# Hand-off of normalised rows from VectorE to the TensorE transposes in four groups, and a closed form for the first squared norm

A Trainium2 kernel in raw Bass, reviewed for correctness before it was run.

## The reference

~~~python
import numpy as np
import jax
import jax.numpy as jnp
def _softmax(x, axis=-1):
    return jax.nn.softmax(x, axis=axis)
def _gelu(x):
    return jax.nn.gelu(x, approximate=True)
def _silu(x):
    return jax.nn.silu(x)
def _sigmoid(x):
    return jax.nn.sigmoid(x)
def _layernorm(x, axis=-1, eps=1e-05):
    m = jnp.mean(x, axis=axis, keepdims=True)
    v = jnp.var(x, axis=axis, keepdims=True)
    return (x - m) / jnp.sqrt(v + eps)
def _scatter_add(tgt, idx, src, axis=0):
    return tgt.at[idx].add(src)
def _segment_sum(src, seg, n):
    return jax.ops.segment_sum(src, seg, n)
kernel_name = 'mk_adj_ffn_d2_adj_r2_713ed9'
def setup_inputs(seed: int=0):
    np.random.seed(seed)
    _w = jnp.asarray
    def _rec_inputs():
        import jax
        import jax.numpy as jnp
        _gk = jax.random.key(seed)
        x = -0.0005207 + 1.001 * jax.random.normal(jax.random.fold_in(_gk, 1), (2048, 128), jnp.float32)
        _a = jax.random.bernoulli(jax.random.fold_in(_gk, 2), 0.00195312, (2048, 2048))
        _a = jnp.logical_or(_a, jnp.swapaxes(_a, -1, -2))
        _a = jnp.logical_or(_a, jnp.eye(2048, dtype=bool))
        adj = _a.astype(jnp.int32)
        return (x, adj)
    x, adj = _rec_inputs()
    def _L0_gnn_setup():
        import jax, jax.numpy as jnp
        import numpy as np
        MIN_NORM = 1e-15
        EPS = 1e-07
        MASK_FILL = -9000000000000000.0
        def logmap0(x, c):
            K = 1.0 / c
            sqrtK = K ** 0.5
            y = x[:, 1:]
            y_norm = jnp.clip(jnp.linalg.norm(y, axis=-1, keepdims=True), MIN_NORM)
            theta = jnp.clip(x[:, :1] / sqrtK, 1.0 + EPS)
            res = sqrtK * jnp.arccosh(theta) * y / y_norm
            return jnp.concatenate([jnp.zeros_like(x[:, :1]), res], axis=1)
        def proj(x, c):
            K = 1.0 / c
            y = x[:, 1:]
            x0 = jnp.sqrt(K + jnp.sum(y * y, axis=-1, keepdims=True))
            return jnp.concatenate([x0, y], axis=1)
        def expmap0(u, c):
            K = 1.0 / c
            sqrtK = K ** 0.5
            x = u[:, 1:]
            x_norm = jnp.clip(jnp.linalg.norm(x, axis=-1, keepdims=True), MIN_NORM)
            theta = x_norm / sqrtK
            res = jnp.concatenate([sqrtK * jnp.cosh(theta), sqrtK * jnp.sinh(theta) * x / x_norm], axis=1)
            return proj(res, c)
        key = jax.random.key(seed)
        k1, k2, k3, k4, k5 = jax.random.split(key, 5)
        N, D_in, D_out = (4096, 128, 128)
        x = jax.random.normal(k1, (N, D_in), dtype=jnp.float32)
        adj = jax.random.randint(k2, (N, N), 0, 2, dtype=jnp.int32)
        W_gcn = jax.random.normal(k3, (D_in - 1, D_out - 1), dtype=jnp.float32)
        std_w = 1.414 * (2.0 / (D_out + D_out)) ** 0.5
        W_att = jax.random.normal(k4, (D_out, D_out), dtype=jnp.float32) * std_w
        std_a = 1.414 * (2.0 / (2 * D_out + 1)) ** 0.5
        a_att = jax.random.normal(k5, (2 * D_out, 1), dtype=jnp.float32) * std_a
        return {'x': x, 'adj': adj, 'k': 1, 'W_gcn': W_gcn, 'W_att': W_att, 'a_att': a_att}
    _L0_gnn_all = _L0_gnn_setup()
    _L0_gnn_in = {k: v for k, v in _L0_gnn_all.items() if k in ('W_gcn', 'W_att', 'a_att')}
    del _L0_gnn_all
    def _L0_ffn_setup():
        import jax, jax.numpy as jnp
        import numpy as np
        EPS = 1e-08
        key = jax.random.key(seed)
        kx, kw, kb = jax.random.split(key, 3)
        B, S, K, N = (64, 2048, 128, 128)
        x = jax.random.normal(kx, (B, S, K), dtype=jnp.float32)
        bound_w = np.sqrt(6.0 / K) / np.sqrt(1.0 + 5.0)
        weight = jax.random.uniform(kw, (N, K), dtype=jnp.float32, minval=-bound_w, maxval=bound_w)
        bound_b = 1.0 / np.sqrt(K)
        bias = jax.random.uniform(kb, (N,), dtype=jnp.float32, minval=-bound_b, maxval=bound_b)
        return {'x': x, 'weight': weight, 'bias': bias}
    _L0_ffn_all = _L0_ffn_setup()
    _L0_ffn_in = {k: v for k, v in _L0_ffn_all.items() if k in ('weight', 'bias')}
    del _L0_ffn_all
    def _L1_gnn_setup():
        import jax, jax.numpy as jnp
        import numpy as np
        ALPHA = 0.2
        NEG_INF = -9000000000000000.0
        key = jax.random.key(seed)
        k1, k2, k3, k4 = jax.random.split(key, 4)
        N, F_in, F_out = (4096, 128, 128)
        x = jax.random.normal(k1, (N, F_in), dtype=jnp.float32)
        adj = jax.random.randint(k2, (N, N), 0, 2, dtype=jnp.int32)
        W = jax.random.normal(k3, (F_in, F_out), dtype=jnp.float32) * (1.0 / np.sqrt(F_in))
        a = jax.random.normal(k4, (2 * F_out, 1), dtype=jnp.float32) * 0.05
        return {'x': x, 'adj': adj, 'W': W, 'a': a}
    _L1_gnn_all = _L1_gnn_setup()
    _L1_gnn_in = {k: v for k, v in _L1_gnn_all.items() if k in ('W', 'a')}
    del _L1_gnn_all
    def _L1_ffn_setup():
        import jax, jax.numpy as jnp
        import numpy as np
        DIM = 128
        HEADS = 8
        NUM_KEYS = 128
        NUM_KV = NUM_KEYS ** 2
        PK_TOPK = 16
        FINAL_TOPK = 16
        DIM_KEY = DIM // 2
        P = 2
        def _pk(x, Wq_pk, pk_keys):
            b, n, _ = x.shape
            q = (x @ Wq_pk).reshape(b, n, P, HEADS, DIM_KEY).transpose(2, 0, 1, 3, 4)
            sim = jnp.einsum('pbnhd,pkhd->pbnhk', q, pk_keys)
            scores, idx = jax.lax.top_k(sim, PK_TOPK)
            idx0 = idx[0]
            idx1 = idx[1] * NUM_KEYS
            index = (idx0[..., :, None] + idx1[..., None, :]).reshape(b, n, HEADS, PK_TOPK * PK_TOPK)
            score = (scores[0][..., :, None] + scores[1][..., None, :]).reshape(b, n, HEADS, PK_TOPK * PK_TOPK)
            final_scores, pk_idx = jax.lax.top_k(score, FINAL_TOPK)
            final_indices = jnp.take_along_axis(index, pk_idx, axis=-1)
            final_scores = jax.nn.softmax(final_scores, axis=-1)
            return (final_scores, final_indices)
        key = jax.random.key(seed)
        ks = jax.random.split(key, 7)
        b, n = (2, 512)
        std = 0.02
        x = jax.random.normal(ks[0], (b, n, DIM), dtype=jnp.float32)
        Wq_pk = jax.random.normal(ks[1], (DIM, P * HEADS * DIM_KEY), dtype=jnp.float32) * std
        pk_keys = jax.random.normal(ks[2], (P, NUM_KEYS, HEADS, DIM_KEY), dtype=jnp.float32) * std
        Wq = jax.random.normal(ks[3], (DIM, HEADS * DIM), dtype=jnp.float32) * std
        keys_table = jax.random.normal(ks[4], (NUM_KV * HEADS, DIM), dtype=jnp.float32) * std
        values_table = jax.random.normal(ks[5], (NUM_KV * HEADS, DIM), dtype=jnp.float32) * std
        Wo = jax.random.normal(ks[6], (DIM * HEADS, DIM), dtype=jnp.float32) * std
        return {'x': x, 'Wq_pk': Wq_pk, 'pk_keys': pk_keys, 'Wq': Wq, 'keys_table': keys_table, 'values_table': values_table, 'Wo': Wo}
    _L1_ffn_all = _L1_ffn_setup()
    _L1_ffn_in = {k: v for k, v in _L1_ffn_all.items() if k in ('Wq_pk', 'pk_keys', 'Wq', 'keys_table', 'values_table', 'Wo')}
    del _L1_ffn_all
    return {'x': x, 'adj': adj, 'L0_gnn_W_gcn': _L0_gnn_in['W_gcn'], 'L0_gnn_W_att': _L0_gnn_in['W_att'], 'L0_gnn_a_att': _L0_gnn_in['a_att'], 'L0_ffn_weight': _L0_ffn_in['weight'], 'L0_ffn_bias': _L0_ffn_in['bias'], 'L1_gnn_W': _L1_gnn_in['W'], 'L1_gnn_a': _L1_gnn_in['a'], 'L1_ffn_Wq_pk': _L1_ffn_in['Wq_pk'], 'L1_ffn_pk_keys': _L1_ffn_in['pk_keys'], 'L1_ffn_Wq': _L1_ffn_in['Wq'], 'L1_ffn_keys_table': _L1_ffn_in['keys_table'], 'L1_ffn_values_table': _L1_ffn_in['values_table'], 'L1_ffn_Wo': _L1_ffn_in['Wo']}
def reference(x, adj, L0_gnn_W_gcn, L0_gnn_W_att, L0_gnn_a_att, L0_ffn_weight, L0_ffn_bias, L1_gnn_W, L1_gnn_a, L1_ffn_Wq_pk, L1_ffn_pk_keys, L1_ffn_Wq, L1_ffn_keys_table, L1_ffn_values_table, L1_ffn_Wo):
    import jax
    import jax.numpy as jnp
    def _L0_gnn_ref(x, adj, k, W_gcn, W_att, a_att):
        import jax, jax.numpy as jnp
        import numpy as np
        MIN_NORM = 1e-15
        EPS = 1e-07
        MASK_FILL = -9000000000000000.0
        def logmap0(x, c):
            K = 1.0 / c
            sqrtK = K ** 0.5
            y = x[:, 1:]
            y_norm = jnp.clip(jnp.linalg.norm(y, axis=-1, keepdims=True), MIN_NORM)
            theta = jnp.clip(x[:, :1] / sqrtK, 1.0 + EPS)
            res = sqrtK * jnp.arccosh(theta) * y / y_norm
            return jnp.concatenate([jnp.zeros_like(x[:, :1]), res], axis=1)
        def proj(x, c):
            K = 1.0 / c
            y = x[:, 1:]
            x0 = jnp.sqrt(K + jnp.sum(y * y, axis=-1, keepdims=True))
            return jnp.concatenate([x0, y], axis=1)
        def expmap0(u, c):
            K = 1.0 / c
            sqrtK = K ** 0.5
            x = u[:, 1:]
            x_norm = jnp.clip(jnp.linalg.norm(x, axis=-1, keepdims=True), MIN_NORM)
            theta = x_norm / sqrtK
            res = jnp.concatenate([sqrtK * jnp.cosh(theta), sqrtK * jnp.sinh(theta) * x / x_norm], axis=1)
            return proj(res, c)
        c = float(k)
        N = x.shape[0]
        logx = logmap0(x, c)
        Wx = logx[:, 1:] @ W_gcn
        tmp = jnp.concatenate([jnp.zeros((N, 1), x.dtype), Wx], axis=1)
        fun7 = proj(expmap0(tmp, c), c)
        h_in = logmap0(fun7, c)
        h = h_in @ W_att
        F_ = h.shape[1]
        e = h @ a_att[:F_] + (h @ a_att[F_:]).T
        att = jnp.where(adj > 0, e, MASK_FILL)
        att = jax.nn.softmax(att, axis=1)
        h_prime = att @ h
        emb = jax.nn.elu(h_prime)
        emb = proj(emb, c)
        out = expmap0(jax.nn.sigmoid(logmap0(emb, c)), c)
        return out
    def _L0_ffn_ref(x, weight, bias):
        import jax, jax.numpy as jnp
        import numpy as np
        EPS = 1e-08
        orig_shape = x.shape
        K = weight.shape[1]
        xf = x.reshape(-1, K)
        log_x = jnp.log(jnp.abs(xf) + EPS)
        x_sign = jnp.sign(xf)
        log_w = jnp.log(jnp.abs(weight) + EPS)
        w_sign = jnp.sign(weight)
        mx = jnp.max(log_x, axis=-1, keepdims=True)
        mw = jnp.max(log_w, axis=-1, keepdims=True)
        acc = jnp.einsum('mk,nk->mn', jnp.exp(log_x - mx), jnp.exp(log_w - mw))
        log_out = jnp.log(acc) + mx + mw.T
        out_sign = jnp.sign(jnp.einsum('mk,nk->mn', x_sign, w_sign))
        out = out_sign * jnp.exp(log_out) + bias
        return out.reshape(orig_shape[:-1] + (weight.shape[0],))
    def _L1_gnn_ref(x, adj, W, a):
        import jax, jax.numpy as jnp
        import numpy as np
        ALPHA = 0.2
        NEG_INF = -9000000000000000.0
        h = x @ W
        F_out = h.shape[1]
        a1 = a[:F_out, 0]
        a2 = a[F_out:, 0]
        s1 = h @ a1
        s2 = h @ a2
        e = jax.nn.leaky_relu(s1[:, None] + s2[None, :], negative_slope=ALPHA)
        scores = jnp.where(adj > 0, e, NEG_INF)
        attention = jax.nn.softmax(scores, axis=1)
        h_prime = attention @ h
        return jax.nn.elu(h_prime)
    def _L1_ffn_ref(x, Wq_pk, pk_keys, Wq, keys_table, values_table, Wo):
        import jax, jax.numpy as jnp
        import numpy as np
        DIM = 128
        HEADS = 8
        NUM_KEYS = 128
        NUM_KV = NUM_KEYS ** 2
        PK_TOPK = 16
        FINAL_TOPK = 16
        DIM_KEY = DIM // 2
        P = 2
        def _pk(x, Wq_pk, pk_keys):
            b, n, _ = x.shape
            q = (x @ Wq_pk).reshape(b, n, P, HEADS, DIM_KEY).transpose(2, 0, 1, 3, 4)
            sim = jnp.einsum('pbnhd,pkhd->pbnhk', q, pk_keys)
            scores, idx = jax.lax.top_k(sim, PK_TOPK)
            idx0 = idx[0]
            idx1 = idx[1] * NUM_KEYS
            index = (idx0[..., :, None] + idx1[..., None, :]).reshape(b, n, HEADS, PK_TOPK * PK_TOPK)
            score = (scores[0][..., :, None] + scores[1][..., None, :]).reshape(b, n, HEADS, PK_TOPK * PK_TOPK)
            final_scores, pk_idx = jax.lax.top_k(score, FINAL_TOPK)
            final_indices = jnp.take_along_axis(index, pk_idx, axis=-1)
            final_scores = jax.nn.softmax(final_scores, axis=-1)
            return (final_scores, final_indices)
        b, n, d = x.shape
        q = (x @ Wq).reshape(b, n, HEADS, DIM) * DIM ** (-0.5)
        kv_scores, indices = _pk(x, Wq_pk, pk_keys)
        offsets = jnp.arange(HEADS, dtype=indices.dtype) * NUM_KV
        ind = indices + offsets[None, None, :, None]
        k = jnp.einsum('bnhk,bnhkd->bnhd', kv_scores, keys_table[ind])
        v = jnp.einsum('bnhk,bnhkd->bnhd', kv_scores, values_table[ind])
        sim = jnp.einsum('bihd,bjhd->bhij', q, k)
        neg = -jnp.finfo(sim.dtype).max
        causal = jnp.tril(jnp.ones((n, n), dtype=bool))
        sim = jnp.where(causal, sim, neg)
        attn = jax.nn.softmax(sim, axis=-1)
        out = jnp.einsum('bhij,bjhd->bhid', attn, v)
        out = out.transpose(0, 2, 1, 3).reshape(b, n, HEADS * DIM)
        return out @ Wo
    x = x + _L0_gnn_ref(_layernorm(x, axis=-1), adj, 1, L0_gnn_W_gcn, L0_gnn_W_att, L0_gnn_a_att)
    x = x + _L0_ffn_ref(_layernorm(x, axis=-1)[None], L0_ffn_weight, L0_ffn_bias)[0]
    x = x + _L1_gnn_ref(_layernorm(x, axis=-1), adj, L1_gnn_W, L1_gnn_a)
    x = x + _L1_ffn_ref(_layernorm(x, axis=-1)[None], L1_ffn_Wq_pk, L1_ffn_pk_keys, L1_ffn_Wq, L1_ffn_keys_table, L1_ffn_values_table, L1_ffn_Wo)[0]
    return x
_drawn_inputs = setup_inputs
def setup_inputs(seed=0):
    import zlib
    import numpy as np
    out = dict(_drawn_inputs(seed))
    spreads = {}
    factors = {'L0_ffn_bias': 21.429,
     'L1_gnn_a': 64.0,
     'L1_ffn_Wq_pk': 41.873,
     'L1_ffn_pk_keys': 36.533,
     'L1_ffn_Wq': 64.0,
     'L1_ffn_keys_table': 64.0,
     'L1_ffn_values_table': 42.526,
     'L1_ffn_Wo': 38.18}
    for name, (base, spread) in spreads.items():
        noise = np.random.default_rng([zlib.crc32(name.encode()), seed]).standard_normal(out[name].shape)
        drawn = base * np.exp(spread * noise) if base else spread * noise
        out[name] = jnp.asarray(drawn.astype(out[name].dtype))
    for name, factor in factors.items():
        out[name] = (out[name] * factor).astype(out[name].dtype)
    return out
~~~

## The kernel before

This version passed the check below.

Parts that the change does not touch are left out, as marked.

~~~python
from contextlib import ExitStack
import concourse.bass as bass
from concourse import mybir
F32 = mybir.dt.float32
BF16 = mybir.dt.bfloat16
I32 = mybir.dt.int32
U32 = mybir.dt.uint32
ALU = mybir.AluOpType
ACT = mybir.ActivationFunctionType
X = mybir.AxisListType.X
P = 128
N = 2048
T = N // P
D = 128
G = 4
GT = T // G
GC = N // G
HEADS = 8
NKEY = 128
TOPK = 16
DK = D // 2
NKV = NKEY * NKEY
QSCALE = float(D) ** -0.5
LN_EPS = 1e-5
MASK_FILL = -9e15
CAUSAL_FILL = -1e30
LOWEST = -3.0e38
ARC_MIN = 1.0 + 1e-7
MIN_NORM = 1e-15
LNS_EPS = 1e-8
ALPHA = 0.2
RING = 4
ROW_SLOTS = (3, 6)
OUT_BANKS = (0, 1, 5, 6)
TURN_BANKS = (2, 3, 4)
STAIRS = [(0, 1, 16), (1, 1, 8), (2, 2, 5), (4, 4, 3), (8, 8, 1)]
NCAND = sum(n * w for _, n, w in STAIRS)
# ... lines 38 to 43 left out
def build(nc, x_d, adj_d, wg_d, watt_d, aatt_d, wffn_d, bffn_d, wgat_d, agat_d, wpkq_d, pkk_d, table_d, wo_d, out_d):
    with ExitStack() as ctx:
        def sb(name, shape, dt=F32):
            return ctx.enter_context(nc.sbuf_tensor(name, shape, dt))
        def sem(name):
            return ctx.enter_context(nc.semaphore(name))
        ps = ctx.enter_context(nc.psum_tensor("ps", [P, 8, 512], F32))
# ... lines 51 to 128 left out
        to_act, from_act = sem("to_act"), sem("from_act")
        rows_ready, tr_full, tr_sb = sem("rows_ready"), sem("tr_full"), sem("tr_sb")
        mm_full, mm_read, prep_sb = sem("mm_full"), sem("mm_read"), sem("prep_sb")
        abs_ready, sgn_ready, sgn_full, sgn_sb = sem("abs_ready"), sem("sgn_ready"), sem("sgn_full"), sem("sgn_sb")
# ... lines 133 to 148 left out
        def _(sp):
            sp.dma_start(xs[:, :, :], x_d.rearrange("(t p) d -> p t d", p=P)).then_inc(in_x, 16)
            for t in range(T):
                if t >= 3:
# ... lines 153 to 169 left out
            o = out_d.rearrange("(t p) d -> p t d", p=P)
            sp.dma_start(o[:, 0:T - 3, :], xs[:, 0:T - 3, :]).then_inc(out_done, 16)
            sp.wait_ge(out_ready, 2)
            sp.dma_start(o[:, T - 3:T, :], xs[:, T - 3:T, :]).then_inc(out_done, 16)
            sp.wait_ge(out_done, 32)
        @block.gpsimd
        def _(pool):
# ... lines 177 to 186 left out
            nc.gpsimd.iota(iota[:, :], pattern=[[1, NCAND]], base=0, channel_multiplier=0,
                           allow_small_or_imprecise_dtypes=True).then_inc(const_pool, 1)
            pool.wait_ge(const_pool, 7)
            nc.gpsimd.memset(ones[:, :], 1.0).then_inc(const_ok, 1)
            def gather(t):
                pool.wait_ge(rows_full, 1)
                pool.sem_inc(rows_full, -1)
                pool.wait_ge(slot_free, 1)
                pool.sem_inc(slot_free, -1)
                for k in range(TOPK):
                    nc.gpsimd.indirect_dma_start(
                        ring[:, t % RING, k, :], None, table_d,
                        bass.IndirectOffsetOnAxis(ap=rows[:, t % RING, k:k + 1], axis=0),
                    ).then_inc(gathered[t % RING], 16)
            with pool.Fori(0, HEADS):
                for t in range(T):
                    gather(t)
        @block.vector
        def _(dve):
            v = nc.vector
            c = Count()
            S = [sc[:, i, :] for i in range(24)]
            def bc(a, w):
                return a.unsqueeze(2).to_broadcast([P, T, w])
            def ask():
                dve.wait_ge(from_act, 1)
                dve.sem_inc(from_act, -1)
            def layernorm():
                dve.wait_ge(dve_done, c.n)
                for t in range(T):
                    v.bn_stats(stats[:, t, :], xs[:, t, :]).then_inc(dve_done, c.one())
                dve.wait_ge(dve_done, c.n)
                for t in range(T):
                    v.bn_aggr(mv[:, t, :], stats[:, t, :]).then_inc(dve_done, c.one())
                dve.wait_ge(dve_done, c.n)
                v.tensor_scalar(S[0], mv[:, :, 1], LN_EPS, None, ALU.add).then_inc(to_act, 1)
                ask()
                v.reciprocal(S[2], S[1]).then_inc(dve_done, c.one())
                dve.wait_ge(dve_done, c.n)
                v.tensor_tensor(S[1], S[0], S[2], ALU.mult).then_inc(dve_done, c.one())
                dve.wait_ge(dve_done, c.n)
                v.tensor_tensor(S[1], S[1], S[2], ALU.mult).then_inc(dve_done, c.one())
                dve.wait_ge(dve_done, c.n)
                v.tensor_scalar(S[1], S[1], -0.5, 1.5, ALU.mult, ALU.add).then_inc(dve_done, c.one())
                dve.wait_ge(dve_done, c.n)
                v.tensor_tensor(S[2], S[2], S[1], ALU.mult).then_inc(dve_done, c.one())
                dve.wait_ge(dve_done, c.n)
                for t in range(T):
                    v.tensor_scalar(xn[:, t, :], xs[:, t, :], mv[:, t, 0:1], S[2][:, t:t + 1],
                                         ALU.subtract, ALU.mult).then_inc(dve_done, c.one())
                dve.wait_ge(dve_done, c.n)
            def square_sum(out, a, buf):
                v.tensor_tensor(buf[:, :, 1:D], a[:, :, 1:D], a[:, :, 1:D], ALU.mult).then_inc(dve_done, c.one())
                dve.wait_ge(dve_done, c.n)
                v.tensor_reduce(out, buf[:, :, 1:D], X, ALU.add).then_inc(dve_done, c.one())
                dve.wait_ge(dve_done, c.n)
            dve.wait_ge(in_x, 16)
            layernorm()
            square_sum(S[3], xn, u)
            v.tensor_scalar(S[5], xn[:, :, 0], ARC_MIN, None, ALU.max).then_inc(dve_done, c.one())
            dve.wait_ge(dve_done, c.n)
            v.tensor_scalar(S[6], S[5], 1.0, None, ALU.subtract).then_inc(dve_done, c.one())
            dve.wait_ge(dve_done, c.n)
            v.scalar_tensor_tensor(S[4], S[5], 1.0, S[6], ALU.add, ALU.mult).then_inc(to_act, 1)
            ask()
            v.tensor_tensor(S[9], S[5], S[8], ALU.add).then_inc(to_act, 1)
            v.tensor_scalar(S[10], S[7], MIN_NORM, None, ALU.max).then_inc(dve_done, c.one())
            dve.wait_ge(dve_done, c.n)
            v.reciprocal(S[11], S[10]).then_inc(dve_done, c.one())
            ask()
            dve.wait_ge(dve_done, c.n)
            v.tensor_tensor(S[13], S[12], S[11], ALU.mult).then_inc(dve_done, c.one())
            v.memset(xn[:, :, 0:1], 0.0).then_inc(dve_done, c.one())
            dve.wait_ge(dve_done, c.n)
            v.tensor_tensor(xn[:, :, 1:D], xn[:, :, 1:D], bc(S[13], D - 1), ALU.mult).then_inc(rows_ready, 1)
            for g in range(G):
                dve.wait_ge(mm_full, 1)
                dve.sem_inc(mm_full, -1)
                v.tensor_copy(uf[:, g * GC:(g + 1) * GC], ps[:, 4 + g, :]).then_inc(dve_done, c.one())
            dve.wait_ge(dve_done, c.n)
            v.tensor_tensor(xn[:, :, 1:D], u[:, :, 1:D], u[:, :, 1:D], ALU.mult).then_inc(dve_done, c.one())
            dve.wait_ge(dve_done, c.n)
            v.tensor_reduce(S[3], xn[:, :, 1:D], X, ALU.add).then_inc(to_act, 1)
            ask()
            v.tensor_scalar(S[5], S[4], MIN_NORM, None, ALU.max).then_inc(to_act, 1)
            ask()
            v.reciprocal(S[8], S[5]).then_inc(dve_done, c.one())
            v.tensor_tensor(S[9], S[6], S[7], ALU.subtract).then_inc(dve_done, c.one())
            dve.wait_ge(dve_done, c.n)
            v.scalar_tensor_tensor(S[10], S[9], 0.5, S[8], ALU.mult, ALU.mult).then_inc(dve_done, c.one())
            dve.wait_ge(dve_done, c.n)
            v.tensor_tensor(S[11], S[10], S[4], ALU.mult).then_inc(dve_done, c.one())
            dve.wait_ge(dve_done, c.n)
            v.tensor_tensor(S[12], S[11], S[11], ALU.mult).then_inc(dve_done, c.one())
            v.tensor_scalar(S[13], S[11], MIN_NORM, None, ALU.max).then_inc(dve_done, c.one())
            dve.wait_ge(dve_done, c.n)
            v.tensor_scalar(S[14], S[12], 1.0, None, ALU.add).then_inc(to_act, 1)
            v.reciprocal(S[16], S[13]).then_inc(dve_done, c.one())
            ask()
            v.tensor_scalar(S[17], S[15], ARC_MIN, None, ALU.max).then_inc(dve_done, c.one())
            dve.wait_ge(dve_done, c.n)
            v.tensor_scalar(S[18], S[17], 1.0, None, ALU.subtract).then_inc(dve_done, c.one())
            v.tensor_tensor(S[22], S[10], S[16], ALU.mult).then_inc(dve_done, c.one())
            dve.wait_ge(dve_done, c.n)
            v.scalar_tensor_tensor(S[19], S[17], 1.0, S[18], ALU.add, ALU.mult).then_inc(to_act, 1)
            ask()
            v.tensor_tensor(S[21], S[17], S[20], ALU.add).then_inc(to_act, 1)
            ask()
            v.tensor_tensor(S[2], S[22], S[0], ALU.mult).then_inc(dve_done, c.one())
            dve.wait_ge(dve_done, c.n)
            v.tensor_tensor(xn[:, :, :], u[:, :, :], bc(S[2], D), ALU.mult).then_inc(rows_ready, 1)
            def prepare(layer):
                for g in range(G):
                    dve.wait_ge(h_full, 1)
                    dve.sem_inc(h_full, -1)
                    v.tensor_copy(hBf[:, g * GC:(g + 1) * GC], ps[:, 4 + g, :]).then_inc(h_sb, 1)
                dve.wait_ge(s_full1, 1)
                dve.sem_inc(s_full1, -1)
                v.tensor_copy(s1[:, :], ps[:, 4, 0:T]).then_inc(dve_done, c.one())
                for g in range(G):
                    dve.wait_ge(s2_full, 1)
                    dve.sem_inc(s2_full, -1)
                    v.tensor_copy(s2b[:, g * GC:(g + 1) * GC], ps[:, g, :]).then_inc(dve_done, c.one())
                dve.wait_ge(dve_done, c.n)
                dve.sem_inc(s2_sb, 1)
            def masked(layer, t):
                if layer == 0:
                    dve.wait_ge(in_adj[t % 3], 16 * (t // 3 + 1))
                    v.tensor_scalar(maskb[:, t, :], staged[:, t % 3, :], 0.0, MASK_FILL, ALU.is_le, ALU.mult).then_inc(dve_done, c.one())
                    dve.wait_ge(dve_done, c.n)
                    dve.sem_inc(staged_free, 1)
                slots = ROW_SLOTS[layer]
                if t >= slots:
                    dve.wait_ge(p_used, 1)
                    dve.sem_inc(p_used, -1)
                v.tensor_tensor_reduce(prow_of(layer, t), s2b[:, :], maskb[:, t, :], 1.0, LOWEST,
                                            ALU.add, ALU.max, mrow[:, t:t + 1]).then_inc(dve_done, c.one())
                if layer == 1 and t > 0:
                    leaky(t - 1)
                dve.wait_ge(dve_done, c.n)
                col = slice(t, t + 1)
                if layer == 0:
                    v.tensor_tensor(mq[:, col], mrow[:, col], s1[:, col], ALU.add).then_inc(dve_done, c.one())
                    dve.wait_ge(dve_done, c.n)
                    v.tensor_tensor(nb[:, col], s1[:, col], mq[:, col], ALU.subtract).then_inc(t_ready, 1)
                else:
                    dve.sem_inc(t_ready, 1)
                    v.tensor_tensor(mq[:, col], mrow[:, col], s1[:, col], ALU.add).then_inc(dve_done, c.one())
                    dve.wait_ge(dve_done, c.n)
                    v.scalar_tensor_tensor(mm[:, col], mq[:, col], ALPHA, mq[:, col], ALU.mult, ALU.max).then_inc(dve_done, c.one())
                    dve.wait_ge(dve_done, c.n)
                    v.tensor_scalar(nb[:, col], mm[:, col], -1.0, None, ALU.mult).then_inc(dve_done, c.one())
            def leaky(t):
                dve.wait_ge(v_ready, 1)
                dve.sem_inc(v_ready, -1)
                row = prow_of(1, t)
                v.scalar_tensor_tensor(row, row, ALPHA, row, ALU.mult, ALU.max).then_inc(lr_ready, 1)
            def collect(t):
                dve.wait_ge(hp_full, 1)
                dve.sem_inc(hp_full, -1)
                v.reciprocal(rinv[:, t:t + 1], rsum[:, t:t + 1]).then_inc(dve_done, c.one())
                dve.wait_ge(dve_done, c.n)
                v.tensor_scalar(u[:, t, :], ps[:, OUT_BANKS[t % 4], 0:D], rinv[:, t:t + 1], None, ALU.mult).then_inc(dve_done, c.one())
                dve.wait_ge(dve_done, c.n)
                dve.sem_inc(hp_free, 1)
            def attend(layer):
                slots = ROW_SLOTS[layer]
                lag = slots if layer == 0 else slots - 1
                for t in range(T):
                    masked(layer, t)
# ... lines 357 to 364 left out
            def elu():
                v.tensor_scalar(xnf, uf, 0.0, None, ALU.min).then_inc(to_act, 1)
                ask()
                v.scalar_tensor_tensor(hBf, xnf, -1.0, uf, ALU.add, ALU.max).then_inc(dve_done, c.one())
                dve.wait_ge(dve_done, c.n)
            dve.wait_ge(in_w, 16 * 7)
            dve.wait_ge(const_ok, 1)
            for layer in range(2):
                v.tensor_scalar(a2b[:, layer, :], ones[:, :], avec[:, layer, 1:2], None, ALU.mult).then_inc(dve_done, c.one())
            v.scalar_tensor_tensor(wabs[:, :], wffn[:, :], -1.0, wffn[:, :], ALU.mult, ALU.max).then_inc(dve_done, c.one())
            dve.wait_ge(dve_done, c.n)
            v.tensor_scalar(wabs[:, :], wabs[:, :], LNS_EPS, None, ALU.add).then_inc(dve_done, c.one())
            dve.wait_ge(dve_done, c.n)
            dve.sem_inc(prep_sb, 1)
            prepare(0)
            attend(0)
            elu()
            square_sum(S[3], hB, xn)
            v.tensor_scalar(S[4], S[3], 1.0, None, ALU.add).then_inc(to_act, 1)
            ask()
            v.tensor_scalar(S[7], S[6], ARC_MIN, None, ALU.max).then_inc(dve_done, c.one())
            v.tensor_scalar(S[10], S[5], MIN_NORM, None, ALU.max).then_inc(dve_done, c.one())
            dve.wait_ge(dve_done, c.n)
            v.tensor_scalar(S[8], S[7], 1.0, None, ALU.subtract).then_inc(dve_done, c.one())
            v.reciprocal(S[11], S[10]).then_inc(dve_done, c.one())
            dve.wait_ge(dve_done, c.n)
# ... lines 391 to 394 left out
            v.tensor_tensor(S[15], S[14], S[11], ALU.mult).then_inc(dve_done, c.one())
            dve.wait_ge(dve_done, c.n)
            v.tensor_tensor(xn[:, :, 1:D], hB[:, :, 1:D], bc(S[15], D - 1), ALU.mult).then_inc(to_act, 1)
            ask()
            v.tensor_scalar(hB[:, :, 1:D], xn[:, :, 1:D], 0.5, 0.5, ALU.mult, ALU.add).then_inc(dve_done, c.one())
            dve.wait_ge(dve_done, c.n)
            v.tensor_tensor(u[:, :, 1:D], hB[:, :, 1:D], hB[:, :, 1:D], ALU.mult).then_inc(dve_done, c.one())
            dve.wait_ge(dve_done, c.n)
            v.tensor_reduce(S[3], u[:, :, 1:D], X, ALU.add).then_inc(to_act, 1)
            ask()
            v.tensor_scalar(S[5], S[4], MIN_NORM, None, ALU.max).then_inc(to_act, 1)
            ask()
            v.reciprocal(S[8], S[5]).then_inc(dve_done, c.one())
            v.tensor_tensor(S[9], S[6], S[7], ALU.subtract).then_inc(dve_done, c.one())
            dve.wait_ge(dve_done, c.n)
            v.scalar_tensor_tensor(S[10], S[9], 0.5, S[8], ALU.mult, ALU.mult).then_inc(dve_done, c.one())
            dve.wait_ge(dve_done, c.n)
            v.tensor_tensor(S[11], S[10], S[4], ALU.mult).then_inc(dve_done, c.one())
            v.tensor_tensor(u[:, :, 1:D], hB[:, :, 1:D], bc(S[10], D - 1), ALU.mult).then_inc(dve_done, c.one())
            dve.wait_ge(dve_done, c.n)
            v.tensor_tensor(S[12], S[11], S[11], ALU.mult).then_inc(dve_done, c.one())
            dve.wait_ge(dve_done, c.n)
            v.tensor_scalar(S[14], S[12], 1.0, None, ALU.add).then_inc(to_act, 1)
            v.tensor_tensor(xs[:, :, 1:D], xs[:, :, 1:D], u[:, :, 1:D], ALU.add).then_inc(dve_done, c.one())
            ask()
            v.tensor_tensor(xs[:, :, 0], xs[:, :, 0], S[15], ALU.add).then_inc(dve_done, c.one())
            layernorm()
            dve.sem_inc(rows_ready, 1)
            for g in range(G):
                dve.wait_ge(xT_sb, 1)
                dve.sem_inc(xT_sb, -1)
                cols = slice(g * GC, (g + 1) * GC)
                v.scalar_tensor_tensor(hT[:, cols], aT[:, cols], -1.0, aT[:, cols], ALU.mult, ALU.max).then_inc(dve_done, c.one())
                dve.wait_ge(dve_done, c.n)
                v.tensor_scalar(hT[:, cols], hT[:, cols], LNS_EPS, None, ALU.add).then_inc(abs_ready, 1)
            for g in range(G):
                dve.wait_ge(sgn_sb, 1)
                dve.sem_inc(sgn_sb, -1)
                cols = slice(g * GC, (g + 1) * GC)
                v.tensor_tensor(xnf[:, cols], ps[:, g, :], uf[:, cols], ALU.mult).then_inc(dve_done, c.one())
                dve.wait_ge(dve_done, c.n)
                v.tensor_tensor(xn[:, g * GT:(g + 1) * GT, :], xn[:, g * GT:(g + 1) * GT, :],
                                     bffn[:, :].unsqueeze(1).to_broadcast([P, GT, D]), ALU.add).then_inc(dve_done, c.one())
                dve.wait_ge(dve_done, c.n)
                v.tensor_tensor(xsf[:, cols], xsf[:, cols], xnf[:, cols], ALU.add).then_inc(dve_done, c.one())
            layernorm()
            dve.sem_inc(rows_ready, 1)
            prepare(1)
            attend(1)
            elu()
            v.tensor_tensor(xsf, xsf, hBf, ALU.add).then_inc(dve_done, c.one())
            layernorm()
            dve.sem_inc(rows_ready, 1)
            def find_start(t):
                s = t % 2
                dve.wait_ge(sim_sb, 1)
                dve.sem_inc(sim_sb, -1)
                dve.sem_inc(bank0_free, 1)
                for p in range(2):
                    v.max(half[:, p, 0, 0:8], sim[:, s, p * NKEY:(p + 1) * NKEY]).then_inc(dve_done, c.one())
            def find_replace(t):
                s = t % 2
                for p in range(2):
                    one = sim[:, s, p * NKEY:(p + 1) * NKEY]
                    v.match_replace(simr[:, p, :], half[:, p, 0, 0:8], one, LOWEST).then_inc(dve_done, c.one())
                for p in range(2):
                    one = sim[:, s, p * NKEY:(p + 1) * NKEY]
                    v.max_index(pos[:, p, 0:8], half[:, p, 0, 0:8], one).then_inc(dve_done, c.one())
            def find_second(t):
                for p in range(2):
                    v.max(half[:, p, 0, 8:16], simr[:, p, :]).then_inc(dve_done, c.one())
            def find_index(t):
                for p in range(2):
                    v.max_index(pos[:, p, 8:16], half[:, p, 0, 8:16], simr[:, p, :]).then_inc(dve_done, c.one())
            def find_rows(t):
                v.tensor_copy(half[:, 0, 1, :], pos[:, 0, :]).then_inc(dve_done, c.one())
                v.tensor_scalar(half[:, 1, 1, :], pos[:, 1, :], float(NKEY), hoff[:, 0:1], ALU.mult, ALU.add).then_inc(dve_done, c.one())
            def find_pairs(t):
                at = 0
                for i0, n, w in STAIRS:
                    out = cand[:, :, at:at + n * w].rearrange("p c (i j) -> p c i j", i=n)
                    first = half[:, 0, :, i0:i0 + n].unsqueeze(3).to_broadcast([P, 2, n, w])
                    second = half[:, 1, :, 0:w].unsqueeze(2).to_broadcast([P, 2, n, w])
                    v.tensor_tensor(out, first, second, ALU.add).then_inc(dve_done, c.one())
                    at += n * w
            def find_best(t):
                v.max(best[:, t % 2, 0:8], cand[:, 0, :]).then_inc(dve_done, c.one())
            def find_best_replace(t):
                v.match_replace(candr[:, :], best[:, t % 2, 0:8], cand[:, 0, :], LOWEST).then_inc(dve_done, c.one())
                v.max_index(bpos[:, 0:8], best[:, t % 2, 0:8], cand[:, 0, :]).then_inc(dve_done, c.one())
                v.tensor_scalar(nbest[:, t % 2:t % 2 + 1], best[:, t % 2, 0:1], -1.0, None, ALU.mult).then_inc(dve_done, c.one())
            def find_best_second(t):
                v.max(best[:, t % 2, 8:16], candr[:, :]).then_inc(best_ready, 1)
            def find_best_index(t):
                v.max_index(bpos[:, 8:16], best[:, t % 2, 8:16], candr[:, :]).then_inc(dve_done, c.one())
            def look_up_1(t):
                v.tensor_copy(bposf[:, :], bpos[:, :]).then_inc(dve_done, c.one())
            def look_up_2(t):
                v.tensor_tensor(pick[:, :, :], bposf[:, :].unsqueeze(2).to_broadcast([P, TOPK, NCAND]),
                                     iota[:, :].unsqueeze(1).to_broadcast([P, TOPK, NCAND]), ALU.is_equal).then_inc(dve_done, c.one())
            def look_up_3(t):
                v.tensor_tensor(pick[:, :, :], pick[:, :, :],
                                     cand[:, 1, :].unsqueeze(1).to_broadcast([P, TOPK, NCAND]), ALU.mult).then_inc(dve_done, c.one())
            def look_up_4(t):
                v.tensor_reduce(rowf[:, :], pick[:, :, :], X, ALU.add).then_inc(dve_done, c.one())
            def look_up_5(t):
                v.tensor_copy(rows[:, t % RING, :], rowf[:, :]).then_inc(rows_full, 1)
            def weigh(t):
# ... lines 503 to 505 left out
                dve.wait_ge(dve_done, c.n)
                v.tensor_scalar(wgt[:, t % 4, :], wexp[:, t % 2, :], wrec[:, t % 2:t % 2 + 1], None, ALU.mult).then_inc(dve_done, c.one())
            def find_all(t):
                for f in (find_start, find_replace, find_second, find_index, find_rows, find_pairs, find_best,
# ... lines 510 to 521 left out
            def sum_rows(t, k):
                row, w = ring[:, t % RING, k, :], wgt[:, t % 4, k:k + 1]
                a = acc[:, t % 2, k % 2, :]
                if k < 2:
                    v.tensor_scalar(a, row, w, None, ALU.mult).then_inc(dve_done, c.one())
                else:
                    v.scalar_tensor_tensor(a, row, w, a, ALU.mult, ALU.add).then_inc(dve_done, c.one())
                return c.n
            def score_max(t):
                dve.wait_ge(s_full, 1)
                dve.sem_inc(s_full, -1)
                v.reduce_max(nmax[:, t % 2:t % 2 + 1],
                             ps[:, 4:8, :].rearrange("p b n -> p (b n)")[:, 0:(t + 1) * P], X,
                             negate=True).then_inc(nmax_full, 1)
            def add_out(t):
                dve.wait_ge(proj_full, 1)
# ... lines 538 to 540 left out
                if t == T - 1:
                    dve.sem_inc(wo_used, 1)
                v.scalar_tensor_tensor(xs[:, t, :], ps[:, 1, P:2 * P], prec[:, t % 4:t % 4 + 1], xs[:, t, :],
                                       ALU.mult, ALU.add).then_inc(bank1_free, 1)
            def add_sums(t):
                v.tensor_tensor(kv[:, t, :], acc[:, t % 2, 0, :], acc[:, t % 2, 1, :], ALU.add).then_inc(kv_full, 1)
            def step(h, t, first, last):
                a = (t + 2) % T
                find = not (last and t >= T - 2)
                prev = not (first and t == 0)
                if t == T - 2 and find:
                    v.tensor_scalar(hoff[:, :], hoff[:, :], float(NKV), None, ALU.add).then_inc(dve_done, c.one())
                if find:
                    find_start(a)
# ... lines 555 to 559 left out
                n1 = sum_rows(t, 1)
                if not (first and t < 2):
                    add_out((t - 2) % T)
                if t == 1:
# ... lines 564 to 672 left out
        def _(act):
            s = nc.scalar
            S = [sc[:, i, :] for i in range(24)]
# ... lines 676 to 713 left out
            def attend(layer):
# ... lines 715 to 723 left out
                def probs(t):
                    row = prow_of(layer, t)
                    if layer == 0:
                        act.wait_ge(t_ready, 1)
                        act.sem_inc(t_ready, -1)
                    else:
                        act.wait_ge(lr_ready, 1)
                        act.sem_inc(lr_ready, -1)
# ... lines 732 to 739 left out
                for t in range(T):
# ... lines 741 to 744 left out
                    turned_probs(4 * t + 2)
                    if layer == 1 and t + 3 < T:
                        add_s1(t + 3)
                    turned_probs(4 * t + 3)
# ... lines 749 to 753 left out
            answer(S[14], S[13], ACT.Ln)
            answer(xn[:, :, 1:D], xn[:, :, 1:D], ACT.Tanh, scale=0.5)
            answer(S[4], S[3], ACT.Sqrt)
            act.wait_ge(to_act, 1)
# ... lines 758 to 793 left out
            def softmax(t):
                act.wait_ge(nmax_full, 1)
                act.sem_inc(nmax_full, -1)
                L = (t + 1) * P
# ... lines 798 to 813 left out
            def step(t, first, last):
                if not (last and t >= T - 1):
                    exp_best((t + 1) % T)
                if not (last and t >= T - 3):
                    project_out((t + 3) % T)
                if t == 1:
                    key_out(0)
                if not (first and t == 0):
                    softmax((t - 1) % T)
                    turned_out((t - 1) % T, PARITY[(t - 1) % T])
                if t > 0:
                    key_out(t)
            project_out(0)
            project_out(1)
            exp_best(0)
            project_out(2)
            for t in range(T):
                step(t, True, False)
            with act.Fori(1, HEADS - 1):
                for t in range(T):
                    step(t, False, False)
            for t in range(T):
                step(t, False, True)
            softmax(T - 1)
            turned_out(T - 1, PARITY[T - 1])
        @block.tensor
        def _(pe):
            m = nc.tensor
            def turn(rows_sem):
                pe.wait_ge(rows_sem, 1)
                pe.sem_inc(rows_sem, -1)
                for g in range(G):
                    for i in range(GT):
                        ins = m.transpose(ps[:, g, i * P:(i + 1) * P], xn[:, g * GT + i, :], ident[:, :])
                    ins.then_inc(tr_full, 1)
            pe.wait_ge(const_ok, 1)
            turn(rows_ready)
            pe.wait_ge(in_wg, 16)
            for g in range(G):
                pe.wait_ge(tr_sb, 1)
                pe.sem_inc(tr_sb, -1)
                for i in range(GT):
                    t = g * GT + i
                    ins = m.matmul(ps[:, 4 + g, i * P:(i + 1) * P], aT[:, t * P:(t + 1) * P], wg[:, :],
                                   start=True, stop=True)
                ins.then_inc(mm_full, 1)
            turn(rows_ready)
            def prepare(w, layer):
                for g in range(G):
                    pe.wait_ge(tr_sb, 1)
                    pe.sem_inc(tr_sb, -1)
                    m.matmul(ps[:, g, :], w[:, :], aT[:, g * GC:(g + 1) * GC], start=True, stop=True).then_inc(hT_full, 1)
                for g in range(G):
                    for i in range(GT):
                        t = g * GT + i
                        ins = m.matmul(ps[:, 4 + g, i * P:(i + 1) * P], aT[:, t * P:(t + 1) * P], w[:, :],
                                       start=True, stop=True)
                    ins.then_inc(h_full, 1)
                pe.wait_ge(h_sb, 1)
                pe.sem_inc(h_sb, -1)
                pe.wait_ge(hT_sb, G)
                pe.sem_inc(hT_sb, -G)
                for t in range(T):
                    ins = m.matmul(ps[:, 4, t:t + 1], hT[:, t * P:(t + 1) * P], avec[:, layer, 0:1], start=True, stop=True)
                ins.then_inc(s_full1, 1)
                for g in range(G):
                    m.matmul(ps[:, g, :], a2b[:, layer, :], hT[:, g * GC:(g + 1) * GC], start=True, stop=True).then_inc(s2_full, 1)
                pe.wait_ge(h_sb, G - 1)
                pe.sem_inc(h_sb, -(G - 1))
                pe.wait_ge(s2_sb, 1)
                pe.sem_inc(s2_sb, -1)
            def attend(layer):
                blocks = [(t, b) for t in range(T) for b in range(T // 4)]
                def turn_probs(n):
# ... lines 888 to 892 left out
                    for i in range(4):
                        j = 4 * b + i
                        ins = m.transpose(ps[:, TURN_BANKS[n % 3], i * P:(i + 1) * P], row[:, j * P:(j + 1) * P], ident[:, :])
                    ins.then_inc(pt_full, 1)
                def sum_probs(n):
                    t, b = blocks[n]
                    if b == 0 and t >= 4:
                        pe.wait_ge(hp_free, 1)
                        pe.sem_inc(hp_free, -1)
                    pe.wait_ge(pt_sb, 1)
                    pe.sem_inc(pt_sb, -1)
                    for i in range(4):
                        j = 4 * b + i
                        ins = m.matmul(ps[:, OUT_BANKS[t % 4], 0:D], ptg[:, n % 3, i * P:(i + 1) * P], hB[:, j, :],
                                       start=(j == 0), stop=(j == T - 1))
                        if b == 1 and i == 0:
                            ins.then_inc(p_used, 1)
                    if b == T // 4 - 1:
                        ins.then_inc(hp_full, 1)
                turn_probs(0)
                turn_probs(1)
# ... lines 914 to 923 left out
            attend(0)
            turn(rows_ready)
            pe.wait_ge(sign_ok, 1)
            for g in range(G):
                pe.wait_ge(sgn_ready, 1)
                pe.sem_inc(sgn_ready, -1)
                for i in range(GT):
                    t = g * GT + i
                    m.matmul(ps[:, g, i * P:(i + 1) * P], hT[:, t * P:(t + 1) * P], wabs[:, :], start=True, stop=True)
                for i in range(GT):
                    t = g * GT + i
                    ins = m.matmul(ps[:, 4 + g, i * P:(i + 1) * P], sgT[:, t * P:(t + 1) * P], wsgn[:, :],
                                   start=True, stop=True)
                ins.then_inc(sgn_full, 1)
            turn(rows_ready)
            prepare(wgat, 1)
            attend(1)
            turn(rows_ready)
            pe.wait_ge(tr_sb, G)
            pe.sem_inc(tr_sb, -G)
            def project(t):
# ... lines 945 to 949 left out
                cols = aT[:, t * P:(t + 1) * P]
                m.matmul(ps[:, 0, 0:P], wpkq[:, 0:D], cols, start=True, stop=True)
                m.matmul(ps[:, 0, P:2 * P], wpkq[:, D:2 * D], cols, start=True, stop=True).then_inc(qp_full, 1)
                pe.wait_ge(qp_sb, 1)
                pe.sem_inc(qp_sb, -1)
                m.matmul(ps[:, 0, 2 * P:4 * P], qpk[:, :], keyd[:, :], start=True, stop=True).then_inc(sim_full, 1)
            def turn_keys(t):
                pe.wait_ge(kv_full, 1)
                pe.sem_inc(kv_full, -1)
                m.transpose(ps[:, 2, 0:P], kv[:, t, 0:D], ident[:, :]).then_inc(kt_full, 1)
            def scores(t):
# ... lines 961 to 966 left out
                m.matmul(own, ident[:, :], causal[:, :], start=True, stop=False)
                m.matmul(own, qT[:, t % 8, :], kT[:, t * P:(t + 1) * P], start=False, stop=True).then_inc(s_full, 1)
            def values(t, parity):
                pe.wait_ge(prob_full, 1)
                pe.sem_inc(prob_full, -1)
                last = t // 4
                def turn_probs(b):
                    for j in range(4 * b, min(4 * b + 4, t + 1)):
                        ins = m.transpose(ps[:, 2 + (parity + b) % 2, j % 4 * P:(j % 4 + 1) * P],
                                          prob[:, t % 2, j * P:(j + 1) * P], ident[:, :])
                    ins.then_inc(pt_full, 1)
                turn_probs(0)
                pe.wait_ge(bank1_free, 1)
                pe.sem_inc(bank1_free, -1)
                for b in range(last + 1):
# ... lines 982 to 985 left out
                    for j in range(4 * b, min(4 * b + 4, t + 1)):
                        ins = m.matmul(ps[:, 1, 0:P], kv[:, j, D:2 * D], pts[:, (parity + b) % 2, j % 4 * P:(j % 4 + 1) * P],
                                       start=(j == 0), stop=(j == t))
                ins.then_inc(ot_full, 1)
                if t == 0:
                    pe.wait_ge(wo_in, 16)
                    pe.sem_inc(wo_in, -16)
                pe.wait_ge(ot_sb, 1)
                pe.sem_inc(ot_sb, -1)
                m.matmul(ps[:, 1, P:2 * P], oT[:, :], wo[:, :], start=True, stop=True).then_inc(proj_full, 1)
            def step(t, first, last):
                if not (last and t >= T - 3):
# ... lines 998 to 1017 left out
PARITY = [sum(s // 4 + 1 for s in range(t)) % 2 for t in range(T)]
def kernel(x, adj, L0_gnn_W_gcn, L0_gnn_W_att, L0_gnn_a_att, L0_ffn_weight, L0_ffn_bias, L1_gnn_W, L1_gnn_a,
# ... lines 1020 to 1042 left out
    args = [nc.dram_tensor(n, a.shape, mybir.dt.from_np(a.dtype), kind="ExternalInput").ap() for n, a in arrays.items()]
    args.append(nc.dram_tensor("out", (N, D), F32, kind="ExternalOutput").ap())
# ... lines 1045 to 1048 left out
~~~

## The change

TensorE used to wait for all sixteen row tiles before the first transpose of a turn. The change signals `rows_ready` once per group of four tiles, both in `layernorm` and in the two scaling steps of the first layer, and `turn` takes one signal per group, so transposes and the copies to `aT` overlap the rest of the VectorE work. The first layer's squared norm is also taken from the layernorm statistics, as D·var·rstd² minus the square of column 0. That replaces a full-width multiply and reduce through `u`.

~~~diff
--- before.py
+++ after.py
@@ -210,9 +210,9 @@
                 return a.unsqueeze(2).to_broadcast([P, T, w])
             def ask():
                 dve.wait_ge(from_act, 1)
                 dve.sem_inc(from_act, -1)
-            def layernorm():
+            def layernorm(to_turn=True):
                 dve.wait_ge(dve_done, c.n)
                 for t in range(T):
                     v.bn_stats(stats[:, t, :], xs[:, t, :]).then_inc(dve_done, c.one())
                 dve.wait_ge(dve_done, c.n)
@@ -231,19 +231,30 @@
                 dve.wait_ge(dve_done, c.n)
                 v.tensor_tensor(S[2], S[2], S[1], ALU.mult).then_inc(dve_done, c.one())
                 dve.wait_ge(dve_done, c.n)
                 for t in range(T):
-                    v.tensor_scalar(xn[:, t, :], xs[:, t, :], mv[:, t, 0:1], S[2][:, t:t + 1],
-                                         ALU.subtract, ALU.mult).then_inc(dve_done, c.one())
+                    ins = v.tensor_scalar(xn[:, t, :], xs[:, t, :], mv[:, t, 0:1], S[2][:, t:t + 1],
+                                         ALU.subtract, ALU.mult)
+                    if to_turn and t % GT == GT - 1:
+                        ins.then_inc(rows_ready, 1)
+                    else:
+                        ins.then_inc(dve_done, c.one())
                 dve.wait_ge(dve_done, c.n)
             def square_sum(out, a, buf):
                 v.tensor_tensor(buf[:, :, 1:D], a[:, :, 1:D], a[:, :, 1:D], ALU.mult).then_inc(dve_done, c.one())
                 dve.wait_ge(dve_done, c.n)
                 v.tensor_reduce(out, buf[:, :, 1:D], X, ALU.add).then_inc(dve_done, c.one())
                 dve.wait_ge(dve_done, c.n)
             dve.wait_ge(in_x, 16)
-            layernorm()
-            square_sum(S[3], xn, u)
+            layernorm(to_turn=False)
+            v.tensor_tensor(S[3], S[2], S[2], ALU.mult).then_inc(dve_done, c.one())
+            v.tensor_tensor(S[4], xn[:, :, 0], xn[:, :, 0], ALU.mult).then_inc(dve_done, c.one())
+            dve.wait_ge(dve_done, c.n)
+            v.tensor_tensor(S[3], S[3], mv[:, :, 1], ALU.mult).then_inc(dve_done, c.one())
+            dve.wait_ge(dve_done, c.n)
+            v.scalar_tensor_tensor(S[3], S[3], float(D), S[4], ALU.mult, ALU.subtract).then_inc(dve_done, c.one())
+            dve.wait_ge(dve_done, c.n)
+            v.tensor_scalar(S[3], S[3], 0.0, None, ALU.max).then_inc(dve_done, c.one())
             v.tensor_scalar(S[5], xn[:, :, 0], ARC_MIN, None, ALU.max).then_inc(dve_done, c.one())
             dve.wait_ge(dve_done, c.n)
             v.tensor_scalar(S[6], S[5], 1.0, None, ALU.subtract).then_inc(dve_done, c.one())
             dve.wait_ge(dve_done, c.n)
@@ -257,9 +268,12 @@
             dve.wait_ge(dve_done, c.n)
             v.tensor_tensor(S[13], S[12], S[11], ALU.mult).then_inc(dve_done, c.one())
             v.memset(xn[:, :, 0:1], 0.0).then_inc(dve_done, c.one())
             dve.wait_ge(dve_done, c.n)
-            v.tensor_tensor(xn[:, :, 1:D], xn[:, :, 1:D], bc(S[13], D - 1), ALU.mult).then_inc(rows_ready, 1)
+            for g in range(G):
+                four = slice(g * GT, (g + 1) * GT)
+                v.tensor_tensor(xn[:, four, 1:D], xn[:, four, 1:D],
+                                S[13][:, four].unsqueeze(2).to_broadcast([P, GT, D - 1]), ALU.mult).then_inc(rows_ready, 1)
             for g in range(G):
                 dve.wait_ge(mm_full, 1)
                 dve.sem_inc(mm_full, -1)
                 v.tensor_copy(uf[:, g * GC:(g + 1) * GC], ps[:, 4 + g, :]).then_inc(dve_done, c.one())
@@ -293,9 +307,12 @@
             v.tensor_tensor(S[21], S[17], S[20], ALU.add).then_inc(to_act, 1)
             ask()
             v.tensor_tensor(S[2], S[22], S[0], ALU.mult).then_inc(dve_done, c.one())
             dve.wait_ge(dve_done, c.n)
-            v.tensor_tensor(xn[:, :, :], u[:, :, :], bc(S[2], D), ALU.mult).then_inc(rows_ready, 1)
+            for g in range(G):
+                four = slice(g * GT, (g + 1) * GT)
+                v.tensor_tensor(xn[:, four, :], u[:, four, :],
+                                S[2][:, four].unsqueeze(2).to_broadcast([P, GT, D]), ALU.mult).then_inc(rows_ready, 1)
             def prepare(layer):
                 for g in range(G):
                     dve.wait_ge(h_full, 1)
                     dve.sem_inc(h_full, -1)
@@ -418,9 +435,8 @@
             v.tensor_tensor(xs[:, :, 1:D], xs[:, :, 1:D], u[:, :, 1:D], ALU.add).then_inc(dve_done, c.one())
             ask()
             v.tensor_tensor(xs[:, :, 0], xs[:, :, 0], S[15], ALU.add).then_inc(dve_done, c.one())
             layernorm()
-            dve.sem_inc(rows_ready, 1)
             for g in range(G):
                 dve.wait_ge(xT_sb, 1)
                 dve.sem_inc(xT_sb, -1)
                 cols = slice(g * GC, (g + 1) * GC)
@@ -437,15 +453,13 @@
                                      bffn[:, :].unsqueeze(1).to_broadcast([P, GT, D]), ALU.add).then_inc(dve_done, c.one())
                 dve.wait_ge(dve_done, c.n)
                 v.tensor_tensor(xsf[:, cols], xsf[:, cols], xnf[:, cols], ALU.add).then_inc(dve_done, c.one())
             layernorm()
-            dve.sem_inc(rows_ready, 1)
             prepare(1)
             attend(1)
             elu()
             v.tensor_tensor(xsf, xsf, hBf, ALU.add).then_inc(dve_done, c.one())
             layernorm()
-            dve.sem_inc(rows_ready, 1)
             def find_start(t):
                 s = t % 2
                 dve.wait_ge(sim_sb, 1)
                 dve.sem_inc(sim_sb, -1)
@@ -839,11 +853,11 @@
         @block.tensor
         def _(pe):
             m = nc.tensor
             def turn(rows_sem):
-                pe.wait_ge(rows_sem, 1)
-                pe.sem_inc(rows_sem, -1)
                 for g in range(G):
+                    pe.wait_ge(rows_sem, 1)
+                    pe.sem_inc(rows_sem, -1)
                     for i in range(GT):
                         ins = m.transpose(ps[:, g, i * P:(i + 1) * P], xn[:, g * GT + i, :], ident[:, :])
                     ins.then_inc(tr_full, 1)
             pe.wait_ge(const_ok, 1)
~~~

## The check

The check is the build for the chip, then a run in the instruction-level simulator with its race detector on. The run must end, and the outputs must be finite and agree with the reference within bounds. The ways it can end:

A. it passes
B. a data race: two accesses to the same memory (SBUF, PSUM or DRAM) that nothing orders, a PSUM bank conflict among them
C. a semaphore race: a wait that different increments can meet, or an increment or clear that is not ordered with a wait and can change what the wait sees
D. deadlock or hang: instructions wait on each other for ever, whether the build finds the cycle, the simulator stops, or the run times out
E. NaN or inf turns up in an output or on the way
F. wrong values: finite, but they differ from the reference by more than the check allows
G. a read of memory that was never written or still holds another tile's data, or an access out of bounds
H. the build refuses the kernel: no space, an operand or instruction that the hardware rules do not allow, or a check of the builder such as low-precision accumulation
I. the chip stops the program with an error

## The review, before the run

**Counts on `rows_ready`.** `turn(rows_ready)` is called five times, and each call now does `pe.wait_ge(rows_sem, 1)` and `pe.sem_inc(rows_sem, -1)` four times, which makes 20. VectorE supplies 4 from the `S[13]` loop and 4 from the `S[2]` loop. Three `layernorm()` calls add 12, at t = 3, 7, 11 and 15. The first call passes `to_turn=False`, and the three old `dve.sem_inc(rows_ready, 1)` lines are gone. The total is 20 against 20. VectorE waits on nothing from TensorE inside these loops, so no cycle arises. All increments come from one engine in order and one engine consumes them, as with `mm_full` and `tr_full`.

**Counts on `dve_done`.** In a signalling layernorm, 12 of the 16 tiles call `c.one()`. The other four neither increment `dve_done` nor advance `c.n`, so the closing `dve.wait_ge(dve_done, c.n)` can be met.

**Tiles 0 to 2 of each group (least trusted place).** They increment only `dve_done`, while TensorE is released by tile 3's `rows_ready`. This is sound only if VectorE instructions complete in order and the checker credits that. The passing version already relies on it. In layer 1, `nb[:, col]` ends `masked(t)` with a `dve_done` increment and no wait after it. `leaky(t)` then signals `lr_ready`, which releases the ScalarE row work that needs `nb`. For early t, no visible wait on `dve_done` separates the two. TensorE's last-only `ins.then_inc(tr_full, 1)` has the same form.

**Signalled tiles that VectorE itself does not wait for.**
- After the FFN layernorm, the next VectorE work waits for `xT_sb` and touches `hT` and `aT`. `xnf` and `xsf` are rewritten only after all four `xT_sb`, which follow all four transposes.
- Before `prepare(1)`, `h_full` follows the whole turn.
- After the last layernorm, `find_start` needs `sim_sb`, which comes after TensorE's `tr_sb` wait for G. `xs` is rewritten only after `proj_full`.
- After the `S[13]` loop, `mm_full` implies that the whole turn is finished, so the later overwrite of `xn` is ordered.
- After the `S[2]` loop, VectorE prepares `a2b` and `wabs`, which are disjoint from `xn` and `u`, and then waits for `h_full`.

**New overlap.** TensorE reads `xn` tiles of group g while VectorE writes later groups, so the tiles are disjoint. The memset of column 0 is waited for before the `S[13]` loop. ScalarE now copies group g to `aT` while VectorE handles later groups. The buffer declarations are not shown, but even an alias of `aT` with `u` at equal offsets would be disjoint by group.

**PSUM.** `turn` writes banks 0 to 3. Before each turn, earlier VectorE reads of those banks are closed by `dve_done` waits in `collect` and the FFN loop. ScalarE's reads are closed by `tr_sb`, `sgn_ready` and `pt_sb`. Starting a turn a few tiles sooner does not pass any of these. TensorE finishes all four groups before the next matmul phase.

**Closed form.** `mv[:, :, 1]` is the variance used with `LN_EPS`, and xn = (x − mean)·S[2]. So Σxn² = 128·var·S[2]², and subtracting `xn[:, :, 0]` squared leaves columns 1 to 127. The value is near 128 minus a small square, so cancellation is mild, and the clamp at 0 protects the square root. Every dependent step has a wait. The clamp of `S[3]` is covered by the wait before `S[6]`, which precedes the `to_act` signal. `S[4]` as scratch is consumed before it is rewritten.

**Uninitialised reads.** `u` loses its early write, but the `mm_full` copies fill all of `uf` before `u` is read.

**Shapes.** `[P, GT, D-1]` and `[P, GT, D]` broadcasts match their slices, and the same unsqueeze form already serves `bffn`.

Chances: A 91%, B 4%, C 1%, D 1%, E 0.5%, F 1%, G 0.5%, H 0.5%, I 0.5%.
Forecast: A

## The result

The version passed the check.

## Which parts matter

Each of these was run through the same check:

- the change without its part at lines 235 to 245 (from `v.tensor_scalar(xn[:, t, :], xs[:, t, :], mv[:, t, 0:1], S[2][:, t:t +`) of the kernel before: deadlocked ("DeadlockException: Deadlock detected! / simulate(): machine quiescent with 5 timeline(s) still parked — deadlock: /   core 0 I-142: parked on SemWait { wait: SyncWait { sync_type: semaphore, id: 154, ant_name: Some("rows_full"), wait_mode: sem_ge_imm, wait_value: Some(1), wait_reg: None }, receive_overhead_ns: 8 }")
- the change without its part at lines 297 to 422 (from `v.tensor_tensor(xn[:, :, :], u[:, :, :], bc(S[2], D), ALU.mult).then_i`) of the kernel before: deadlocked ("DeadlockException: Deadlock detected! / simulate(): machine quiescent with 5 timeline(s) still parked — deadlock: /   core 0 I-1131: parked on SemWait { wait: SyncWait { sync_type: semaphore, id: 134, ant_name: Some("h_full"), wait_mode: sem_ge_imm, wait_value: Some(1), wait_reg: None }, receive_overhead_ns: 11 }")
- the change without its part at lines 447 to 846 (from `dve.sem_inc(rows_ready, 1)`) of the kernel before: failed with a data race ("RaceCondition: Single-core race (core 0) / READ(work) without proper synchronization with prior op WRITE(work) which is DVE instruction #69, but this READ is only synchronized with DVE instructions through #68. / Prior Instruction I-1069 : DVE TensorTensor out=[dt.float32@work_set+513:[[10240, 128], [128, 4], [1, 127]]] in=[dt.float32@work_set+513:[[10240, 128], [128, 4], [1, 127]], dt.float32@sc_set+212:[[384, 128], [1, 4], [0, 127]]] op=AluOpType.mult  update:S[rows_ready]++1")

## Why

The change holds because every new signal has a matching wait, and each group of `xn` tiles is finished before the transposes that read it are released.

**Counts.** `turn` is called five times and takes one `rows_ready` per group, so it takes 20. VectorE gives 4 in the `S[13]` loop, 4 in the `S[2]` loop and 12 in the three layernorms with `to_turn` left true. Two of the runs with a part left out show what too few increments do, and the third shows what one wait for four groups does.

- **Without lines 235 to 245**, the layernorms send nothing. Only 8 increments exist, and the first two turns use them. In TensorE's code the third turn follows `attend(0)`. In VectorE's code all 8 increments lie before its own `attend(0)`, and its first wait after the second layernorm is on `xT_sb`. By the code, TensorE waits for a ninth signal that never comes, and VectorE waits behind it. The tool text names only the wait on `rows_full`. `look_up_5` raises that semaphore later still in VectorE's code.
- **Without lines 297 to 422**, the second scaling step signals once, so 5 increments stand against 8 waits. In TensorE's code the second `turn` comes before the matmuls that raise `h_full`. In VectorE's code `prepare(0)` and its `h_full` wait come before the next `rows_ready` increment. By the code, TensorE parks at group 1 of the second turn. The tool shows the other side, parked on `h_full`.
- **Without lines 447 to 846**, `turn` takes one signal for all four groups, and the run reports a race. The prior write is at `work_set+513` with `sc_set+212`. Since 212 = 13·16 + 4 and 513 = 4·128 + 1, it is group 1 of the `S[13]` loop. So `xn` starts at the base of `work`. Counting VectorE's compute instructions from the first `bn_stats` makes group 0 #68 and group 1 #69, the same numbers as in the message. One wait covers group 0 only. The wait inside `for g in range(G)` closes this.

**Tiles 0 to 2 of a layernorm group.** They raise only `dve_done`, while TensorE waits on the fourth tile's `rows_ready`. The race text says the read is synchronised "with DVE instructions through #68". That reads as crediting every earlier VectorE instruction along with the signalling one, and the whole version passes with the detector on.

**`dve_done`.** A signalling tile does not call `c.one()`, so `dve.wait_ge(dve_done, c.n)` expects 12 new increments and gets 12. Calling `c.one()` there without sending the increment should leave that wait unmet (not run).

**First layernorm.** `to_turn=False` keeps it from releasing the first turn before the rows are scaled by `S[13]`. Leaving the default would send four early signals, and TensorE could read `xn` while it is rewritten (not run).

**Closed form.** Σ(x−m)² over 128 columns is 128·var, so Σxn² = 128·var·`S[2]`², and subtracting column 0 squared leaves columns 1 to 127. Each dependent step has a `dve_done` wait. The pass shows the result lies within bounds. No run isolates this part: the one that left it out also left out the layernorm signals and deadlocked. How close its values come to `square_sum` is not shown.

## On a chip

The Trainium skill's "VectorE: DVE Perf Modes" says the flush between Vector instructions is not a data-visibility fence, and it reports stale reads between consecutive Vector instructions with no semaphore. It does not say whether the fourth tile's `rows_ready` guarantees on silicon that the three unsignalled tiles before it have landed for TensorE, so the simulator pass leaves that open; no chip run is shown.

## The review in hindsight

The review was right. The deciding step was the count "The total is 20 against 20", and two of the runs with a part left out break that sum and deadlock. It named the unsignalled tiles as the least trusted place and closed them with hand-offs in the passing version that it read as having the same form; the race message's "through #68" supports that reading.

One step was weaker than it sounds. The review called `a2b` and `wabs` "disjoint from `xn` and `u`" although the buffer declarations are left out. The race text later shows `xn` inside a wider tensor, `work`, with 10240 elements per partition, so aliasing among buffers was a real question. The passing run settles it for the check.

## What to carry to other kernels

When one signal for a whole buffer is split into one per group, change the producers and the consumer together and sum increments against waits over every call. Here a producer left at too few signals deadlocked, and a consumer left at one wait per turn raced with the second group. Check also which calls of a shared helper must not signal, and what orders the elements without a signal of their own before the wait; a pass in the simulator does not show that engine order alone does so on a chip.
